# A change to a kernel

A Trainium2 kernel in Tile for eight cores. Each change is traced through the code before it is run; then its result is given, and at the end why.

## The inputs

From the reference program:

~~~python
kernel_name = 'mk_seq_postln_d1_jaxref_r4_702da6'
_drawn_inputs = setup_float32
def setup_float32(seed: int=0):
    np.random.seed(seed)
    _w = jnp.asarray
    def _L0_attn_setup():
        import jax, jax.numpy as jnp
        import numpy as np
        B, T, D = (4, 512, 256)
        def ste_sign(x):
            return jax.lax.stop_gradient(jnp.sign(x) - x) + x
        key = jax.random.key(0)
        kx, kq, kk, kv = jax.random.split(key, 4)
        return {'x': jax.random.normal(kx, (B, T, D), dtype=jnp.float32), 'bv_q': jax.random.normal(kq, (D,), dtype=jnp.float32) * 0.02, 'bv_k': jax.random.normal(kk, (D,), dtype=jnp.float32) * 0.02, 'bv_v': jax.random.normal(kv, (D,), dtype=jnp.float32) * 0.02}
    _L0_attn_in = _L0_attn_setup()
    def _L0_ffn_setup():
        import math
        import jax, jax.numpy as jnp
        import numpy as np
        CAPACITY_FACTOR = 1.25
        key = jax.random.key(0)
        ks = jax.random.split(key, 5)
        B, S, H, F, E = (4, 1024, 256, 256, 32)
        scale_in = 1.0 / math.sqrt(H)
        scale_mid = 1.0 / math.sqrt(F)
        return {'x': jax.random.normal(ks[0], (B, S, H), dtype=jnp.float32), 'w_router': jax.random.normal(ks[1], (H, E), dtype=jnp.float32) * scale_in, 'w_gate': jax.random.normal(ks[2], (E, H, F), dtype=jnp.float32) * scale_in, 'w_up': jax.random.normal(ks[3], (E, H, F), dtype=jnp.float32) * scale_in, 'w_down': jax.random.normal(ks[4], (E, F, H), dtype=jnp.float32) * scale_mid}
    _L0_ffn_in = _L0_ffn_setup()
    _d = {'L0_attn_x': _L0_attn_in['x'], 'L0_attn_bv_q': _L0_attn_in['bv_q'], 'L0_attn_bv_k': _L0_attn_in['bv_k'], 'L0_attn_bv_v': _L0_attn_in['bv_v'], 'L0_ffn_w_router': _L0_ffn_in['w_router'], 'L0_ffn_w_gate': _L0_ffn_in['w_gate'], 'L0_ffn_w_up': _L0_ffn_in['w_up'], 'L0_ffn_w_down': _L0_ffn_in['w_down']}
    _x0 = _d['L0_attn_x']
    _d['L0_attn_x'] = jax.random.normal(jax.random.fold_in(jax.random.key(0), 1), (4, 2048, 256), dtype=_x0.dtype)
    del _x0
    return _d
def setup_float32(seed=0):
    import zlib
    import numpy as np
    out = dict(_drawn_inputs(seed))
    spreads = {}
    factors = {}
    for name, (base, spread) in spreads.items():
        noise = np.random.default_rng([zlib.crc32(name.encode()), seed]).standard_normal(out[name].shape)
        drawn = base * np.exp(spread * noise) if base else spread * noise
        out[name] = jnp.asarray(drawn.astype(out[name].dtype))
    for name, factor in factors.items():
        out[name] = (out[name] * factor).astype(out[name].dtype)
    return out
def setup_inputs():
    return {k: jnp.asarray(v).astype(jnp.bfloat16) for k, v in setup_float32(0).items()}
~~~

## The kernel

This version passes the check below.

~~~python
from concourse import mybir
from concourse.libnrt import PhysicalAddress, get_dma_mask_from_physical, logical_to_physical_core_id
import concourse.bass as bass
G = [list(range(8))]
BF = mybir.dt.bfloat16
F16 = mybir.dt.float16
F32 = mybir.dt.float32
I32 = mybir.dt.int32
U32 = mybir.dt.uint32
ALU = mybir.AluOpType
AF = mybir.ActivationFunctionType
ET = mybir.EngineType
AX = mybir.AxisListType
EPS = 1e-5
MAGIC = 1.5 * 2.0**23
TINY = 2.0**-126
W = 52
NX = 9
NS = 512
NG = 2
ARMS = 512
CAP = 320.0
def input_shard_spec():
    return {"L0_attn_x": (("core_a", "core_b"), None, None)}
def kernel(tc, ins, outs):
    nc = tc.nc
    out = outs[0]
    x = ins["L0_attn_x"]
    bvq, bvk, bvv = ins["L0_attn_bv_q"], ins["L0_attn_bv_k"], ins["L0_attn_bv_v"]
    wr_d = ins["L0_ffn_w_router"]
    with (
        tc.sbuf_pool(name="keep", bufs=1) as keep,
        tc.psum_pool(name="ps", bufs=1) as ps,
    ):
        def bank_y(shape, dt, name):
            return ps.tile(shape, dt, name=name, tag="y", bufs=4)
        def bank_s(shape, dt, name):
            return ps.tile(shape, dt, name=name, tag="s", bufs=3)
        def bank_m(shape, dt, name):
            return ps.tile(shape, dt, name=name, tag="m", bufs=1)
        def kt(shape, dt, name):
            return keep.tile(shape, dt, name=name)
        wts = kt([128, 3, 32, 2, 256], BF, "wts")
        hb = kt([128, 8, 256], BF, "hb")
        logit = kt([128, 8, 32], F32, "logit")
        og = kt([128, 8, 2, 32], BF, "og")
        mx = kt([128, 8, 8], F32, "mx")
        mi = kt([128, 8, 8], U32, "mi")
        pk = kt([128, 40], F32, "pk")
        gpk = kt([128, 8, 40], F32, "gpk")
        slot = kt([128, 8], F32, "slot")
        ident = kt([128, 128], BF, "ident")
        identf = kt([16, 16], F32, "identf")
        ones = kt([128, 128], BF, "ones")
        ustr = kt([128, 128], BF, "ustr")
        usib = kt([128, 128], BF, "usib")
        dif = kt([128, 128], F32, "dif")
        maskb = kt([128, 192], BF, "maskb")
        iot8 = kt([128, 8], F32, "iot8")
        iotp = kt([128, 8], F32, "iotp")
        iot8h = kt([128, 8], F32, "iot8h")
        iote = kt([128, 32], F32, "iote")
        ioteu = kt([128, 32], U32, "ioteu")
        pidc = kt([128, 1], F32, "pidc")
        pc = kt([128, 1], F32, "pc")
        bc = kt([128, 1], F32, "bc")
        wcol = kt([128, 1], F32, "wcol")
        wc2 = kt([128, 1], F32, "wc2")
        sp = kt([128, 4], F32, "sp")
        io16 = kt([128, NS], F16, "io16")
        bef = kt([128, 8], F32, "bef")
        same = kt([128, 8], F32, "same")
        odd = kt([128, 8], F32, "odd")
        rsa = kt([128, 8], F32, "rsa")
        nba = kt([128, 8], F32, "nba")
        zero32 = kt([128, 32], F32, "zero32")
        wr = kt([128, 2, 32], BF, "wr")
        cq = kt([128, 2], F32, "cq")
        bvec = kt([128, 2, 2], BF, "bvec")
        early_cm = tc.sbuf_pool(name="early", bufs=1)
        early = early_cm.__enter__()
        xs = early.tile([128, 16, 256], BF, name="xs")
        vv = early.tile([128, 16, 256], BF, name="vv")
        st = early.tile([128, 2, 2048], BF, name="st")
        qt = early.tile([128, 2, 1024], BF, name="qt")
        mval = early.tile([128, 192], F32, name="mval")
        bvb = early.tile([128, 256], BF, name="bvb")
        xq = early.tile([128, 8, 256], BF, name="xq")
        man = tc.manual_schedule(engines={ET.PE, ET.Activation, ET.DVE, ET.Pool})
        man.__enter__()
        nc.scalar.dma_start(out=bvec[:, 0], in_=bvq[:].rearrange("(h p) -> p h", p=128))
        nc.scalar.dma_start(out=bvec[:, 1], in_=bvk[:].rearrange("(h p) -> p h", p=128))
        nc.gpsimd.dma_start(out=bvb[:], in_=bvv[:].rearrange("(o d) -> o d", o=1).to_broadcast([128, 256]))
        nc.vector.memset(ones[:], 1.0)
        warm = kt([128, 1], F32, "warm")
        nc.vector.memset(warm[:], 0.0)
        epsc = kt([128, 1], F32, "epsc")
        nc.vector.memset(epsc[:], EPS / 4)
        nc.sync.dma_start(out=wr[:], in_=wr_d[:].rearrange("(h p) e -> p h e", p=128))
        nc.scalar.activation(warm[:], warm[:], AF.Sigmoid)
        nc.gpsimd.iota(dif[:], pattern=[[1, 128]], base=0, channel_multiplier=-1, allow_small_or_imprecise_dtypes=True)
        nc.vector.tensor_scalar(ident[:], dif[:], 0.0, None, op0=ALU.is_equal)
        def load_x(c):
            nc.sync.dma_start(
                out=xs[:, 4 * c : 4 * c + 4],
                in_=x[0, 512 * c : 512 * c + 512].rearrange("(k p) d -> p k d", p=128),
            )
        for c in range(4):
            load_x(c)
        apar = nc.scalar.partition_id() & 1
        for c in range(2):
            nc.scalar.dma_start(
                out=xq[:, 4 * c : 4 * c + 4],
                in_=x[0].rearrange("(j a two) d -> two a j d", two=2, a=128)[bass.ds(apar, 1)].rearrange("o a j d -> (o a) j d")[:, 4 * c : 4 * c + 4],
            )
        for e4 in range(8):
            for m, nm in enumerate(("L0_ffn_w_gate", "L0_ffn_w_up", "L0_ffn_w_down")):
                nc.sync.dma_start(
                    out=wts[:, m, 4 * e4 : 4 * e4 + 4],
                    in_=ins[nm][4 * e4 : 4 * e4 + 4].rearrange("e (c p) f -> p e c f", p=128),
                )
        wu = bank_m([128, 128], F32, "wu")
        for _ in range(36):
            nc.tensor.matmul(wu[:], ones[:], ones[:], start=True, stop=True)
        ppid = nc.gpsimd.partition_id()
        vpar = nc.vector.partition_id() & 1
        def iota(t, pattern, mult, base=0):
            nc.gpsimd.iota(t, pattern=pattern, base=base, channel_multiplier=mult, allow_small_or_imprecise_dtypes=True)
        def sign_inplace(o, i, eng=nc.vector):
            eng.tensor_scalar(o, i, -TINY, TINY, op0=ALU.max, op1=ALU.min)
            eng.tensor_scalar(o, o, 1.0 / TINY, None, op0=ALU.mult)
        sgs, tps = {}, {}
        def prep_sign(c):
            sgs[c] = early.tile([128, 4, 256], BF, name="sg", bufs=2)
            sign_inplace(sgs[c][:], xs[:, 4 * c : 4 * c + 4])
        def prep_tr(c):
            tps[c] = [bank_s([128, 4, 128], BF, "tp") for _ in range(2)]
            for h in range(2):
                for k in range(4):
                    nc.tensor.transpose(tps[c][h][:, k], sgs[c][:, k, 128 * h : 128 * h + 128], ident[:])
                o = st[:, h, 512 * c : 512 * c + 512]
                i = tps[c][h][:].rearrange("p k t -> p (k t)")
                if h == 0:
                    nc.scalar.copy(o, i)
                else:
                    nc.vector.tensor_copy(o, i)
        def prep_q(c, h):
            o = qt[:, h, 256 * c : 256 * c + 256]
            par = apar if h == 0 and c < 2 else vpar
            i = st[:, h, 512 * c : 512 * c + 512].rearrange("p (i two) -> p two i", two=2)[:, bass.ds(par, 1)].rearrange("p o i -> p (o i)")
            if h == 0 and c < 2:
                nc.scalar.activation(o, i, AF.Copy, scale=cq[:, h : h + 1])
            else:
                nc.vector.tensor_scalar(o, i, cq[:, h : h + 1], None, op0=ALU.mult)
        def prep_v(c):
            for k in range(4):
                nc.gpsimd.tensor_tensor(vv[:, 4 * c + k], xs[:, 4 * c + k], bvb[:], op=ALU.mult)
        iota(iot8[:], [[1, 8]], 0)
        iota(iotp[:], [[0, 4], [1, 2]], 0)
        iota(mval[:], [[2, 192]], -1, base=-128)
        nc.gpsimd.tensor_copy(pidc[:], iot8[:, bass.ds(ppid, 1)])
        nc.gpsimd.tensor_copy(pc[:], iotp[:, bass.ds(ppid, 1)])
        nc.gpsimd.tensor_scalar(mval[:], mval[:], pc[:], 0.0, op0=ALU.add, op1=ALU.is_lt)
        nc.gpsimd.tensor_scalar(maskb[:], mval[:], -30000.0, None, op0=ALU.mult)
        sign_inplace(bvb[:], bvb[:], nc.gpsimd)
        nc.vector.memset(zero32[:], 0.0)
        nc.vector.tensor_scalar(ustr[:], dif[:], 0.0, None, op0=ALU.is_gt)
        nc.vector.tensor_scalar(identf[:], dif[0:16, 0:16], 0.0, None, op0=ALU.is_equal)
        prep_sign(0)
        prep_sign(1)
        sign_inplace(bvec[:], bvec[:])
        nc.vector.tensor_tensor(cq[:], bvec[:, 0], bvec[:, 1], op=ALU.mult)
        prep_tr(0)
        prep_q(0, 1)
        prep_tr(1)
        prep_q(0, 0)
        prep_q(1, 0)
        prep_q(1, 1)
        prep_v(0)
        prep_v(1)
        def consts():
            iota(iote[:], [[1, 32]], 0)
            iota(ioteu[:], [[1, 32]], 0)
            iota(wcol[:], [[1, 1]], 1)
            iota(sp[:], [[128, 4]], 1)
            iota(iot8h[:], [[1, 4], [0, 2]], 0)
            iota(io16[:], [[1, NS]], 0)
            for _ in range(11):
                yield
            nc.vector.tensor_scalar(wc2[:], wcol[:], -float(W), -float(W + NS), op0=ALU.mult, op1=ALU.add)
            nc.vector.tensor_scalar(bc[:], pidc[:], pc[:], 0.5, op0=ALU.subtract, op1=ALU.mult)
            nc.vector.tensor_scalar(usib[:], dif[:], pc[:], 0.0, op0=ALU.add, op1=ALU.is_gt)
            nc.vector.tensor_scalar(bef[:], iot8h[:], bc[:], None, op0=ALU.is_lt)
            nc.vector.tensor_scalar(same[:], iot8h[:], bc[:], None, op0=ALU.is_equal)
            nc.vector.tensor_scalar(odd[:], iot8[:], pidc[:], None, op0=ALU.not_equal)
            nc.vector.tensor_tensor(same[:], same[:], odd[:], op=ALU.mult)
        def rstd(mv, n, eps, y, nb):
            eng = nc.gpsimd
            v = keep.tile([128, n], F32, name=f"rv{n}", bufs=2)
            t = keep.tile([128, n], F32, name=f"rt{n}", bufs=2)
            nm = keep.tile([128, n], F32, name=f"rm{n}", bufs=2)
            eng.tensor_scalar(v[:], mv[:, :, 1], eps, None, op0=ALU.add)
            eng.tensor_scalar(nm[:], mv[:, :, 0], -1.0, None, op0=ALU.mult)
            eng.tensor_scalar(y.bitcast(I32), v[:].bitcast(I32), -0.5, 1597463007.0, op0=ALU.mult, op1=ALU.add)
            eng.tensor_scalar(v[:], v[:], -0.5, None, op0=ALU.mult)
            for _ in range(2):
                eng.tensor_tensor(t[:], y, y, op=ALU.mult)
                eng.tensor_tensor(t[:], t[:], v[:], op=ALU.mult)
                eng.tensor_scalar(t[:], t[:], 1.5, None, op0=ALU.add)
                eng.tensor_tensor(y, t[:], y, op=ALU.mult)
            eng.tensor_tensor(nb, nm[:], y, op=ALU.mult)
        def stats(src, mv):
            stt = keep.tile([128, 6], F32, name="bst", bufs=4)
            nc.vector.bn_stats(stt[:], src)
            nc.vector.bn_aggr(mv, stt[:])
        yts = {}
        mvs = {}
        ats = {}
        def qk(g, kb):
            base = 4 * g
            j0 = max(kb // 2, base)
            diag = kb // 2 >= base
            at = early.tile([128, 512], BF, name="at", bufs=4)
            n = 128 * (base + 4 - j0)
            q0 = 128 * j0
            sc = bank_s([128, 512], F32, "sc")
            for h in range(2):
                nc.tensor.matmul(
                    sc[:, 0:n], st[:, h, 128 * kb : 128 * kb + 128], qt[:, h, q0 : q0 + n],
                    start=h == 0, stop=(h == 1 and not diag),
                )
            if diag:
                m0 = 64 if kb % 2 == 0 else 0
                nc.tensor.matmul(sc[:, 0:128], ident[:], maskb[:, m0 : m0 + 128], start=False, stop=True)
            nc.scalar.activation(at[:, 0:n], sc[:, 0:n], AF.Sigmoid, scale=0.25)
            ats[g, kb] = at
        def av(g, kb):
            base = 4 * g
            j0 = max(kb // 2, base)
            if kb == 0:
                yts[g] = [bank_y([128, 2, 256], F32, "yacc") for _ in range(2)]
                mvs[g] = keep.tile([128, 4, 2], F32, name="mv1", bufs=2)
            yt, at = yts[g], ats[g, kb]
            for j in range(j0, base + 4):
                y = yt[(j - base) // 2]
                nc.tensor.matmul(
                    y[:, j % 2], at[:, 128 * (j - j0) : 128 * (j - j0) + 128], vv[:, kb],
                    start=kb == 0 and j % 2 == 0, stop=False, skip_group_check=True,
                )
                if kb == 2 * j + 1:
                    nc.tensor.matmul(y[:, j % 2], ident[:], xq[:, j], start=False, stop=True, skip_group_check=True)
            if kb % 4 == 3 and kb // 2 > base:
                stt = [keep.tile([128, 6], F32, name="bst", bufs=4) for _ in range(2)]
                for jj in range(2):
                    nc.vector.bn_stats(stt[jj][:], yt[(kb // 2 - base) // 2][:, jj])
                for jj in range(2):
                    nc.vector.bn_aggr(mvs[g][:, kb // 2 - base - 1 + jj], stt[jj][:])
        ga = kt([128, 8], F32, "ga")
        gate_ = [None]
        pjl = {}
        dl_ = []
        nos, ois, exs, xts, pts, yTs = {}, {}, {}, {}, {}, {}
        hts = {}
        def normal(g, pr):
            yt, mv = yts[g], mvs[g]
            c = slice(4 * g + 2 * pr, 4 * g + 2 * pr + 2)
            rstd(mv[:, 2 * pr : 2 * pr + 2], 2, EPS, rsa[:, c], nba[:, c])
            for _ in range({(0, 0): 12, (0, 1): 9, (1, 0): 8, (1, 1): 6}[g, pr]):
                yield
            for jj in range(2):
                j = 4 * g + 2 * pr + jj
                if g:
                    if jj:
                        yield
                        yield
                    nc.scalar.activation(hb[:, j], yt[pr][:, jj], AF.Identity, scale=rsa[:, j : j + 1], bias=nba[:, j : j + 1])
                else:
                    nc.vector.tensor_scalar(hb[:, j], yt[pr][:, jj], rsa[:, j : j + 1], nba[:, j : j + 1], op0=ALU.mult, op1=ALU.add)
            yield
        def center(g, pr):
            yt, mv = yts[g], mvs[g]
            if pr == 0:
                hts[g] = keep.tile([128, 4, 2, 128], BF, name="ht", bufs=1)
            ht = hts[g]
            ce = keep.tile([128, 2, 256], BF, name="ce", bufs=2)
            if g and pr:
                yield
            for jj in range(2):
                nc.vector.tensor_scalar(ce[:, jj], yt[pr][:, jj], mv[:, 2 * pr + jj, 0:1], None, op0=ALU.subtract)
                if g and pr and jj == 0:
                    yield
            for _ in range(3 if g and pr else 4):
                yield
            tpb = bank_m([128, 2, 2, 128], BF, "tpb")
            for jj in range(2):
                for h in range(2):
                    nc.tensor.transpose(tpb[:, jj, h], ce[:, jj, 128 * h : 128 * h + 128], ident[:])
            nc.vector.tensor_copy(ht[:, 2 * pr : 2 * pr + 2], tpb[:])
            yield
        def route(g):
            base = 4 * g
            js = slice(base, base + 4)
            ht = hts[g]
            for _ in range(1 + g):
                yield
            lg = bank_m([128, 4, 32], F32, "lg")
            for jj in range(4):
                for h in range(2):
                    nc.tensor.matmul(lg[:, jj], ht[:, jj, h], wr[:, h], start=h == 0, stop=h == 1)
            nc.vector.tensor_copy(logit[:, js], lg[:])
            yield
            for j in range(base, base + 4):
                nc.vector.max(mx[:, j], logit[:, j])
            if g:
                yield
            for j in range(base, base + 4):
                nc.vector.max_index(mi[:, j], mx[:, j], logit[:, j])
            if g:
                yield
            ib = ioteu[:].rearrange("p (o e) -> p o e", o=1).to_broadcast([128, 4, 32])
            mb = mi[:, js, 0:1].to_broadcast([128, 4, 32])
            nc.vector.tensor_tensor(og[:, js, 0], ib, mb, op=ALU.is_equal)
            nc.vector.tensor_tensor(og[:, js, 1], ib, mb, op=ALU.is_gt)
            yield
            yield
            rk = bank_m([128, 5, 2, 32], F32, "rk")
            for jj in range(4):
                j = base + jj
                nc.tensor.matmul(rk[:, 4], ones[:], og[:, j], start=jj == 0, stop=jj == 3, skip_group_check=True)
                nc.tensor.matmul(
                    rk[:, 0:4, 0], ones[:], og[:, j : j + 1, 1].to_broadcast([128, 4, 32]), start=False, stop=False, skip_group_check=True
                )
                if jj < 3:
                    nc.tensor.matmul(
                        rk[:, jj + 1 : 4, 0], ones[:], og[:, j : j + 1, 0].to_broadcast([128, 3 - jj, 32]), start=False, stop=False,
                        skip_group_check=True,
                    )
            nc.tensor.matmul(rk[:, 0:4, 0], ustr[:], og[:, js, 0], start=False, stop=True, skip_group_check=True)
            prod = keep.tile([128, 4, 32], F32, name="prod", bufs=2)
            nc.vector.tensor_tensor(prod[:], rk[:, 0:4, 0], og[:, js, 0], op=ALU.mult)
            nos[g] = no = keep.tile([128, 2, 32], F32, name=f"no{g}")
            nc.vector.tensor_copy(no[:], rk[:, 4])
            nc.vector.tensor_reduce(slot[:, js], prod[:], axis=AX.X, op=ALU.add)
            ois[g] = oi = keep.tile([1, 32], I32, name=f"oi{g}")
            nc.vector.tensor_copy(oi[:], no[0:1, 1])
            yield
        def dispatch(g):
            base = 4 * g
            xt = keep.tile([128, 2, NS + W], BF, name=f"xt{g}", tag="xy", bufs=3)
            nc.gpsimd.memset(xt[:, :, NS:], 0.0)
            pjs = []
            for jj in range(4):
                pj = keep.tile([128, NS], BF, name="pj", bufs=8)
                nc.vector.tensor_scalar(pj[:], io16[:], slot[:, base + jj : base + jj + 1], None, op0=ALU.is_equal)
                pjs.append(pj)
                if jj % 2:
                    yield
            if g:
                dl_.append(1)
                yield
                yield
            pjl[g] = pjs
            xp = [bank_y([128, 512], F32, "xp") for _ in range(2)]
            for jj in range(4):
                for h in range(2):
                    nc.tensor.matmul(xp[h][:], hb[:, base + jj, 128 * h : 128 * h + 128], pjs[jj][:], start=jj == 0, stop=jj == 3)
            nc.vector.tensor_copy(xt[:, 0, 0:NS], xp[0][:])
            if g:
                yield
            nc.scalar.copy(xt[:, 1, 0:NS], xp[1][:])
            xts[g] = xt
            yield
        def extras(g):
            no = nos[g]
            def col(name):
                return keep.tile([128, 32], F32, name=name, bufs=2)
            cnt, off = no[:, 0], no[:, 1]
            t0, nx, ei, ee, s0, s1, vvv = (col(n) for n in ("t0", "nx", "ei", "ee", "s0", "s1", "vvv"))
            es = keep.tile([128, 2], F32, name="es", bufs=2)
            nc.vector.tensor_scalar(t0[:], cnt, 1.0 / W, -(W + 1.0) / (2.0 * W), op0=ALU.mult, op1=ALU.add)
            nc.vector.tensor_scalar(t0[:], t0[:], MAGIC, None, op0=ALU.add)
            yield
            nc.vector.tensor_scalar(nx[:], t0[:], MAGIC, 0.0, op0=ALU.subtract, op1=ALU.max)
            nc.vector.tensor_tensor_scan(ei[:], nx[:], zero32[:], 0.0, op0=ALU.add, op1=ALU.add)
            yield
            nc.vector.tensor_tensor(ee[:], ei[:], nx[:], op=ALU.subtract)
            nc.vector.tensor_scalar(s0[:], ee[:], wcol[:], None, op0=ALU.is_le)
            yield
            nc.vector.scalar_tensor_tensor(s1[:], ei[:], wcol[:], s0[:], op0=ALU.is_gt, op1=ALU.mult)
            nc.vector.scalar_tensor_tensor(t0[:], s1[:], 1.0, iote[:], op0=ALU.mult, op1=ALU.mult, accum_out=es[:, 0:1])
            yield
            nc.vector.tensor_tensor(vvv[:], cnt, off, op=ALU.add)
            nc.vector.scalar_tensor_tensor(vvv[:], ee[:], float(W), vvv[:], op0=ALU.mult, op1=ALU.add)
            yield
            nc.vector.scalar_tensor_tensor(t0[:], vvv[:], wc2[:], s1[:], op0=ALU.add, op1=ALU.mult, accum_out=es[:, 1:2])
            nc.vector.tensor_scalar(es[:, 1:2], es[:, 1:2], float(NS), None, op0=ALU.add)
            for _ in range(6 if g else 4):
                yield
            exp_ = bank_m([1, 2, 16], F32, "exp")
            for q in range(2):
                nc.tensor.matmul(exp_[:, q], es[0:16, q : q + 1], identf[:], start=True, stop=True)
            ex = keep.tile([1, 2, 16], I32, name=f"ex{g}")
            nc.vector.tensor_copy(ex[:], exp_[:])
            exs[g] = ex
        def unsort_prep(g):
            base = 4 * g
            js = slice(base, base + 4)
            hl = keep.tile([128, 2, 4], BF, name="hl", bufs=2)
            nc.vector.tensor_copy(hl[:, 0], slot[:, js])
            nc.vector.tensor_tensor(hl[:, 1], slot[:, js], hl[:, 0], op=ALU.subtract)
            yield
            yield
            srow = keep.tile([128, NS], F16, name="srow", bufs=1)
            sr = (bank_m if g else bank_s)([128, 4, 128], F32, "sr")
            for k in range(4):
                for q in range(2):
                    nc.tensor.matmul(
                        sr[:, k], hl[:, q, k : k + 1].to_broadcast([128, 128]), ident[:], start=q == 0, stop=q == 1
                    )
            nc.scalar.copy(srow[:], sr[:].rearrange("p a b -> p (a b)"))
            pt = late.tile([128, 4, NS], BF, name=f"pt{g}")
            for k in range(4):
                if g:
                    yield
                (nc.vector if g else nc.gpsimd).tensor_scalar(pt[:, k], srow[:], sp[:, k : k + 1], None, op0=ALU.is_equal)
            pts[g] = pt
        why = "window starts are prefix sums of token counts, at most 512; experts are at most 31"
        def gate_up(xt, pair):
            m = len(pair)
            gp = bank_s([128, 2, 4, W], F32, "gp")
            for s, (w, o) in enumerate(pair):
                for k in range(2):
                    for f in range(4):
                        nc.tensor.matmul(
                            gp[:, s, f], w[:, f // 2, k, (f % 2) * 128 : (f % 2) * 128 + 128],
                            xt[:, k, bass.ds(o, W)], start=k == 0 and f == 0 and s == 0, stop=k == 1 and f == 3 and s == m - 1,
                            skip_group_check=True,
                        )
            sl = keep.tile([128, 2, 2, W], BF, name="sl", bufs=3)
            hm = keep.tile([128, 2, 2, W], BF, name="hm", bufs=4)
            nc.scalar.activation(sl[:, 0:m], gp[:, 0:m, 0:2], AF.Silu)
            nc.vector.tensor_tensor(hm[:, 0:m], sl[:, 0:m], gp[:, 0:m, 2:4], op=ALU.mult)
            return hm
        def down(g, yT, pair, hm):
            yp = bank_y([128, 2, 2, W], F32, "yp")
            for s, (w, o) in enumerate(pair):
                for hh in range(2):
                    for k in range(2):
                        nc.tensor.matmul(
                            yp[:, s, hh], w[:, 2, k, 128 * hh : 128 * hh + 128], hm[:, s, k],
                            start=k == 0, stop=k == 1,
                        )
            for s, (w, o) in enumerate(pair):
                if g and turn[0] % 2:
                    nc.vector.tensor_copy(yT[:, :, bass.ds(o, W)], yp[:, s])
                else:
                    nc.scalar.copy(yT[:, :, bass.ds(o, W)], yp[:, s])
            turn[0] += 1
        turn = [0]
        pend = []
        def drain():
            g, p, hm = pend.pop(0)
            down(g, yTs[g], p, hm)
        def ffn(g):
            xt, oi = xts[g], ois[g]
            yTs[g] = yT = keep.tile([128, 2, NS + W], BF, name=f"yT{g}", tag="xy", bufs=3)
            fetched = []
            def step(pair, lag=3):
                pend.append((g, pair, gate_up(xt, pair)))
                while len(pend) > lag:
                    drain()
            ws = [keep.tile([128, 3, 2, 256], BF, name="wx", bufs=NX) for _ in range(NX)]
            def fetch():
                es_ = nc.values_load_multi_w_load_instructions(
                    exs[g][0:1, 0, 0:NX], engines=[ET.SP], min_val=0, max_val=31, skip_runtime_bounds_check_because=why
                )[1]
                for i in range(NX):
                    for m, nm in enumerate(("L0_ffn_w_gate", "L0_ffn_w_up", "L0_ffn_w_down")):
                        nc.sync.dma_start(
                            out=ws[i][:, m], in_=ins[nm][bass.ds(es_[i], 1)].rearrange("o (c p) f -> p (o c) f", p=128)
                        )
            for grp in range(4):
                _, os_ = nc.values_load_multi_w_load_instructions(
                    oi[0:1, 8 * grp : 8 * grp + 8], engines=[ET.PE, ET.Activation] + [ET.DVE] * g, min_val=0, max_val=NS,
                    skip_runtime_bounds_check_because=why,
                )
                for q in range(4):
                    step([(wts[:, :, 8 * grp + 2 * q + i], os_[2 * q + i]) for i in range(2)])
                    if g in exs and not fetched:
                        fetched.append(1)
                        fetch()
                    yield
            assert fetched
            _, os_ = nc.values_load_multi_w_load_instructions(
                exs[g][0:1, 1, 0:NX], engines=[ET.PE, ET.Activation] + [ET.DVE] * g, min_val=0, max_val=NS,
                skip_runtime_bounds_check_because=why,
            )
            if g == 0:
                while 1 not in xts:
                    yield
            for q in range((NX + 1) // 2):
                step([(ws[i], os_[i]) for i in range(2 * q, min(NX, 2 * q + 2))], (3, 3, 2, 2, 1)[q] if g else 3)
                yield
            while g and pend:
                drain()
            if g:
                ffn_done.append(1)
        def gates():
            dl = late.tile([128, 8, 32], F32, name="dl")
            nc.gpsimd.tensor_tensor(dl[:], logit[:], mx[:, :, 0:1].to_broadcast([128, 8, 32]), op=ALU.subtract)
            nc.gpsimd.tensor_tensor(dl[:], dl[:], rsa[:].rearrange("p (j o) -> p j o", o=1).to_broadcast([128, 8, 32]), op=ALU.mult)
            while not dl_:
                yield
            nc.scalar.activation(dl[:], dl[:], AF.Exp)
            nc.scalar.activation(warm[:], warm[:], AF.Silu)
            for _ in range(3):
                yield
            zs = late.tile([128, 8], F32, name="zs")
            gate = late.tile([128, 8], F32, name="gate")
            nc.vector.tensor_reduce(zs[:], dl[:], axis=AX.X, op=ALU.add)
            nc.vector.reciprocal(gate[:], zs[:])
            nc.vector.tensor_scalar(gate[:], gate[:], 0.5, None, op0=ALU.mult)
            gate_[0] = gate
            yield
        def exchange():
            nc.vector.tensor_tensor(pk[:, 8:40], nos[0][:, 0], nos[1][:, 0], op=ALU.add)
            nc.vector.tensor_copy(pk[:, 0:8], mi[:, :, 0])
            with tc.collective(replica_groups=G, shared_outs=[gpk[:]], sems=1) as cc:
                (r1,) = cc.sems
                inc = cc.remote_dma_broadcast_einops(gpk[:], pk[:], remote_sem=r1, repeat="R p f -> S p R f")
                cc.wait_inc(r1, inc, acquire=[gpk[:]])
        ohs_ = []
        def others():
            tb = late.tile([128, 32, 8], F32, name="tb", tag="tb")
            cb = late.tile([128, 32], F32, name="cb")
            ts_ = late.tile([128, 8, 8], F32, name="ts")
            sidx = late.tile([128, 8, 1], F32, name="sidx")
            ohs = late.tile([128, 8, 32], BF, name="ohs")
            nc.gpsimd.tensor_tensor(
                ts_[:], gpk[:, :, 0:8].rearrange("p r j -> p j r"), same[:].rearrange("p (o r) -> p o r", o=1).to_broadcast([128, 8, 8]), op=ALU.mult
            )
            nc.gpsimd.tensor_tensor(
                tb[:], gpk[:, :, 8:40].rearrange("p r e -> p e r"), bef[:].rearrange("p (o r) -> p o r", o=1).to_broadcast([128, 32, 8]), op=ALU.mult
            )
            for _ in range(2):
                yield
            nc.vector.tensor_reduce(sidx[:, :, 0], ts_[:], axis=AX.X, op=ALU.add)
            yield
            nc.vector.tensor_tensor(
                ohs[:], iote[:].rearrange("p (o e) -> p o e", o=1).to_broadcast([128, 8, 32]), sidx[:].to_broadcast([128, 8, 32]), op=ALU.is_equal
            )
            yield
            nc.vector.tensor_reduce(cb[:], tb[:], axis=AX.X, op=ALU.add)
            ohs_.extend((ohs, cb))
            yield
        def capacity():
            while len(ohs_) < 2:
                yield
            ohs, cb = ohs_
            yield
            yield
            r2 = bank_s([128, 8, 32], F32, "r2")
            nc.tensor.matmul(r2[:], ustr[:], og[:, :, 0], start=True, stop=False, skip_group_check=True)
            nc.tensor.matmul(r2[:], usib[:], ohs[:], start=False, stop=False, skip_group_check=True)
            for j in range(7):
                for q, o_ in enumerate((og[:, j : j + 1, 0], ohs[:, j : j + 1])):
                    nc.tensor.matmul(
                        r2[:, j + 1 :], ones[:], o_.to_broadcast([128, 7 - j, 32]), start=False, stop=(j == 6 and q == 1),
                        skip_group_check=True,
                    )
            pr8 = late.tile([128, 8, 32], F32, name="pr8", tag="tb")
            nc.vector.tensor_tensor(
                pr8[:], r2[:], cb[:].rearrange("p (o e) -> p o e", o=1).to_broadcast([128, 8, 32]), op=ALU.add
            )
            yield
            nc.vector.tensor_tensor(pr8[:], pr8[:], og[:, :, 0], op=ALU.mult)
            yield
            pos = late.tile([128, 8], F32, name="pos")
            nc.vector.tensor_reduce(pos[:], pr8[:], axis=AX.X, op=ALU.add)
            yield
            while gate_[0] is None:
                yield
            gate = gate_[0]
            nc.vector.scalar_tensor_tensor(ga[:], pos[:], CAP, gate[:], op0=ALU.is_lt, op1=ALU.mult)
            gates_done.append(1)
            yield from gate_slots(0)
            yield from gate_slots(1)
        gates_done = []
        gss = {}
        def gate_slots(g):
            pjs = pjl[g]
            js = slice(4 * g, 4 * g + 4)
            gh = late.tile([128, 2, 4], BF, name="gh", bufs=2)
            nc.vector.tensor_copy(gh[:, 0], ga[:, js])
            nc.vector.tensor_tensor(gh[:, 1], ga[:, js], gh[:, 0], op=ALU.subtract)
            yield
            yield
            gp_ = bank_m([128, 4, 2], F32, "gs")
            for k in range(4):
                for t in range(4):
                    nc.tensor.matmul(gp_[:, k], pjs[t][:, 128 * k : 128 * k + 128], gh[:, :, t], start=t == 0, stop=t == 3)
            gs = late.tile([128, 4], F32, name="gs", bufs=2)
            nc.vector.tensor_reduce(gs[:], gp_[:], axis=AX.X, op=ALU.add)
            gss[g] = gs
            yield
        def finish(g):
            base = 4 * g
            while g not in pts or g not in gss or (g and not ffn_done) or any(p[0] == g for p in pend):
                yield
            yT, pt, gs = yTs[g], pts[g], gss[g]
            ys = late.tile([128, 4, 256], BF, name="ys", bufs=1)
            for h2 in range(2):
                tq = bank_m([128, 2, 2, 128], BF, "tq") if h2 == 0 else bank_s([128, 2, 2, 128], BF, "tq")
                for k in range(2):
                    for h in range(2):
                        nc.tensor.transpose(tq[:, k, h], yT[:, h, 128 * (2 * h2 + k) : 128 * (2 * h2 + k) + 128], ident[:])
                for k in range(2):
                    kk = 2 * h2 + k
                    o, i, a = ys[:, kk], tq[:, k].rearrange("p h t -> p (h t)"), gs[:, kk : kk + 1]
                    if h2 == 0:
                        nc.vector.tensor_scalar(o, i, a, None, op0=ALU.mult)
                    else:
                        nc.scalar.activation(o, i, AF.Copy, scale=a)
            if g:
                nc.scalar.activation(warm[:], warm[:], AF.Sqrt)
                wu = bank_s([128, 128], F32, "wu2")
                for _ in range(10):
                    nc.tensor.matmul(wu[:], ones[:], ones[:], start=True, stop=True)
            yield
            yield
            mv = late.tile([128, 4, 2], F32, name="mv2", bufs=2)
            rs = late.tile([128, 4], F32, name="rs2", bufs=2)
            nb = late.tile([128, 4], F32, name="nb2", bufs=2)
            fin = [keep.tile([128, 2, 256], BF, name=f"fin{g}{pr}") for pr in range(2)]
            def back(zp, t):
                nc.tensor.matmul(zp, ident[:], hb[:, base + t], start=True, stop=False)
                for k in range(4):
                    nc.tensor.matmul(zp, pt[:, k, 128 * t : 128 * t + 128], ys[:, k], start=False, stop=k == 3)
            def stat2(pr, src):
                stt = [keep.tile([128, 6], F32, name="bst", bufs=4) for _ in range(2)]
                for i in range(2):
                    nc.vector.bn_stats(stt[i][:], src[i])
                for i in range(2):
                    nc.vector.bn_aggr(mv[:, 2 * pr + i], stt[i][:])
            if g == 0:
                zk = keep.tile([128, 2, 256], F32, name="zk", tag="ht", bufs=1)
                zs = []
                for pr in range(2):
                    while pr and not (1 in exs and 1 in pts and 1 in gss):
                        yield
                    zb = bank_m([128, 2, 256], F32, "zp")
                    for i in range(2):
                        back(zb[:, i], 2 * pr + i)
                    if pr == 0:
                        nc.scalar.copy(zk[:], zb[:])
                        zb = zk
                    zs += [zb[:, i] for i in range(2)]
                    yield
                    if pr:
                        stat2(0, zs)
                        yield
                        stat2(1, zs[2:])
                rstd(mv, 4, EPS / 4, rs[:], nb[:])
                for _ in range(6):
                    yield
                for t in range(4):
                    nc.scalar.activation(fin[t // 2][:, t % 2], zs[t], AF.Identity, scale=rs[:, t : t + 1], bias=nb[:, t : t + 1])
                    if t % 2:
                        send(t // 2, fin[t // 2])
                        yield
                return
            for pr in range(2):
                c = slice(2 * pr, 2 * pr + 2)
                zs = [bank_y([128, 256], F32, "zp")[:] for _ in range(2)]
                for i in range(2):
                    back(zs[i], 2 * pr + i)
                stat2(pr, zs)
                nc.scalar.activation(rs[:, c], mv[:, c, 1], AF.Sqrt, bias=epsc[:])
                nc.vector.reciprocal(rs[:, c], rs[:, c])
                nc.vector.scalar_tensor_tensor(nb[:, c], mv[:, c, 0], -1.0, rs[:, c], op0=ALU.mult, op1=ALU.mult)
                for i in range(2):
                    t = 2 * pr + i
                    if i:
                        nc.vector.tensor_scalar(fin[pr][:, i], zs[i], rs[:, t : t + 1], nb[:, t : t + 1], op0=ALU.mult, op1=ALU.add)
                    else:
                        nc.scalar.activation(fin[pr][:, i], zs[i], AF.Identity, scale=rs[:, t : t + 1], bias=nb[:, t : t + 1])
                send(2 + pr, fin[pr])
        ffn_done = []
        ags = []
        def send(pc_, fin):
            ag = ags[pc_]
            for arm in tc.SwitchCoreId([ET.Pool], n=ARMS):
                rank, root = arm.logical % 8, arm.logical - arm.logical % 8
                phys = [logical_to_physical_core_id(root + r, arm.node_id_4, trn_type="TRN2") for r in range(8)]
                assert phys[rank] == arm.pa.phys
                if rank == 0:
                    if pc_ == 0:
                        cc.wait_entry_barrier(synchronizes=[a[:] for a in ags])
                    n = sum(bin(get_dma_mask_from_physical(p, phys[0])).count("1") for p in phys[1:])
                    cc.wait_inc(cc.sems[pc_], n, acquire=[ag[:]])
                else:
                    to = PhysicalAddress.from_phys(phys[0])
                    cc.remote_dma(
                        ag[:, rank - 1], fin[:], remote_sem=cc.sems[pc_], pid=to.pnc, routing_id=arm.pa.rid,
                        dma_engine_mask=get_dma_mask_from_physical(phys[rank], phys[0]),
                    )
            for r in range(8):
                nc.sync.dma_start(
                    out=out[r // 2, 512 * pc_ : 512 * pc_ + 512].rearrange("(j a two) d -> two a j d", two=2, a=128)[r % 2],
                    in_=ag[:, r - 1] if r else fin[:],
                )
        def chain(*gens):
            for gen in gens:
                yield from gen
        def call(f, *a):
            f(*a)
            yield
        items = [(0, kb) for kb in range(8)] + [(1, kb) for kb in range(16)]
        later = {1: (prep_sign, 2), 2: (prep_tr, 2), 3: (prep_sign, 3), 4: (prep_tr, 3)}
        def both(*gens):
            gens = list(gens)
            while gens:
                for gen in list(gens):
                    if next(gen, gens) is gens:
                        gens.remove(gen)
                yield
        def after(n, gen):
            for _ in range(n):
                yield
            yield from gen
        active = []
        def advance():
            for gen in list(active):
                if next(gen, active) is active:
                    active.remove(gen)
        for n in range(len(items) + 2):
            if n < len(items):
                qk(*items[n])
            if n >= 2:
                av(*items[n - 2])
                g, kb = items[n - 2]
                if kb == 8 * g + 3:
                    active.append(center(g, 0))
                    active.append(normal(g, 0))
                if kb == 8 * g + 7:
                    active.append(normal(g, 1))
                    if g == 0:
                        active.append(chain(center(0, 1), route(0), both(dispatch(0), extras(0))))
            if n in later:
                f, c = later[n]
                f(c)
                if f is prep_tr:
                    prep_v(c)
                    prep_q(c, 0)
                    prep_q(c, 1)
            if n == 5:
                active.append(consts())
            if n < len(items) + 1:
                advance()
        nc.scalar.activation(warm[:], warm[:], AF.Silu)
        active.append(chain(center(1, 1), route(1), both(gates(), chain(call(exchange), after(2, others())), after(1, dispatch(1)), after(1, extras(1)))))
        early_cm.__exit__(None, None, None)
        late_cm = tc.sbuf_pool(name="late", bufs=1)
        late = late_cm.__enter__()
        for i in range(4):
            ag = late.tile([128, 7, 2, 256], BF, name=f"ag{i}")
            ags.append(ag)
        active.append(capacity())
        active.append(after(3, unsort_prep(0)))
        advance()
        while 0 not in xts:
            advance()
        for n, _ in enumerate(ffn(0)):
            advance()
            if 18 <= n < 22:
                nc.gpsimd.memset(ags[n - 18][:].bitcast(F32), 0.0)
        while 1 not in xts:
            advance()
        ccm = tc.collective(replica_groups=G, shared_outs=[a[:] for a in ags], sems=4)
        cc = ccm.__enter__()
        active.append(chain(finish(0), finish(1)))
        active.append(after(2, unsort_prep(1)))
        for _ in ffn(1):
            advance()
        while active:
            advance()
        ccm.__exit__(None, None, None)
        man.__exit__(None, None, None)
        late_cm.__exit__(None, None, None)
~~~

## The check

Each version is built for the chip and then run in the instruction-level simulator with its race detector on. The run must end, and the outputs must be finite and agree with the reference within bounds. A version can fail by a data race, a semaphore race, a deadlock, NaN or inf, wrong values, a read of memory that it has not written, or a refusal by the build. The simulator fills memory that was never written with NaN and refuses most reads of bytes that still belong to an earlier tile. Tile gives a tile its slot at its first write; tiles of one tag take their slots in the order in which the code first writes them, while other ready work may be reordered; a deadlock over slots is found when the kernel is built. The race detector takes semaphore waits and drains, with what follows from them, as order. Queue order serves between TensorE's matmuls and transposes, except in the row-tile case below; on another engine it does not order a compute instruction's write after an earlier compute instruction's read, whatever the distance. It also counts as data races, when nothing orders them, two engines on one PSUM bank and 32-partition quadrant, reads included; two matmuls from different row tiles of one tiling mode into one bank and quadrant; and two Pool instructions in which different Q7 cores both read or both write the same 16 partitions, the cores being counted from each operand's start partition. A wait on an engine's compute instruction covers its earlier compute instructions. Most reads of SBUF or PSUM bytes last written under another tensor's name are refused, padding included.

## Change 1, to the kernel above

~~~diff
--- before.py
+++ after.py
@@ -16,6 +16,7 @@
 TINY = 2.0**-126
 W = 52
 NX = 9
+NX0 = 4
 NS = 512
 NG = 2
 ARMS = 512
@@ -336,7 +337,7 @@
                         skip_group_check=True,
                     )
             nc.tensor.matmul(rk[:, 0:4, 0], ustr[:], og[:, js, 0], start=False, stop=True, skip_group_check=True)
-            prod = keep.tile([128, 4, 32], F32, name="prod", bufs=2)
+            prod = keep.tile([128, 4, 32], F32, name="prod", bufs=1)
             nc.vector.tensor_tensor(prod[:], rk[:, 0:4, 0], og[:, js, 0], op=ALU.mult)
             nos[g] = no = keep.tile([128, 2, 32], F32, name=f"no{g}")
             nc.vector.tensor_copy(no[:], rk[:, 4])
@@ -401,6 +402,7 @@
                 nc.tensor.matmul(exp_[:, q], es[0:16, q : q + 1], identf[:], start=True, stop=True)
             ex = keep.tile([1, 2, 16], I32, name=f"ex{g}")
             nc.vector.tensor_copy(ex[:], exp_[:])
+            nc.vector.tensor_scalar(ex[:, 0, 15:16], ei[0:1, 31:32], float(NX0), None, op0=ALU.is_gt)
             exs[g] = ex
         def unsort_prep(g):
             base = 4 * g
@@ -425,9 +427,9 @@
                 (nc.vector if g else nc.gpsimd).tensor_scalar(pt[:, k], srow[:], sp[:, k : k + 1], None, op0=ALU.is_equal)
             pts[g] = pt
         why = "window starts are prefix sums of token counts, at most 512; experts are at most 31"
-        def gate_up(xt, pair):
+        def gate_up(xt, pair, spill=""):
             m = len(pair)
-            gp = bank_s([128, 2, 4, W], F32, "gp")
+            gp = (bank_y if spill else bank_s)([128, 2, 4, W], F32, "gp")
             for s, (w, o) in enumerate(pair):
                 for k in range(2):
                     for f in range(4):
@@ -436,8 +438,8 @@
                             xt[:, k, bass.ds(o, W)], start=k == 0 and f == 0 and s == 0, stop=k == 1 and f == 3 and s == m - 1,
                             skip_group_check=True,
                         )
-            sl = keep.tile([128, 2, 2, W], BF, name="sl", bufs=3)
-            hm = keep.tile([128, 2, 2, W], BF, name="hm", bufs=4)
+            sl = keep.tile([128, 2, 2, W], BF, name="sl" + spill, bufs=1 if spill else 3)
+            hm = keep.tile([128, 2, 2, W], BF, name="hm" + spill, bufs=1 if spill else 4)
             nc.scalar.activation(sl[:, 0:m], gp[:, 0:m, 0:2], AF.Silu)
             nc.vector.tensor_tensor(hm[:, 0:m], sl[:, 0:m], gp[:, 0:m, 2:4], op=ALU.mult)
             return hm
@@ -474,11 +476,20 @@
                 es_ = nc.values_load_multi_w_load_instructions(
                     exs[g][0:1, 0, 0:NX], engines=[ET.SP], min_val=0, max_val=31, skip_runtime_bounds_check_because=why
                 )[1]
-                for i in range(NX):
+                def load(i):
                     for m, nm in enumerate(("L0_ffn_w_gate", "L0_ffn_w_up", "L0_ffn_w_down")):
                         nc.sync.dma_start(
                             out=ws[i][:, m], in_=ins[nm][bass.ds(es_[i], 1)].rearrange("o (c p) f -> p (o c) f", p=128)
                         )
+                for i in range(NX0):
+                    load(i)
+                more = nc.values_load_multi_w_load_instructions(
+                    exs[g][0:1, 0, 15:16], engines=[ET.SP], min_val=0, max_val=1, skip_runtime_bounds_check_because=why
+                )[1][0]
+                for arm in tc.Switch({ET.SP: more}, 2):
+                    if arm:
+                        for i in range(NX0, NX):
+                            load(i)
             for grp in range(4):
                 _, os_ = nc.values_load_multi_w_load_instructions(
                     oi[0:1, 8 * grp : 8 * grp + 8], engines=[ET.PE, ET.Activation] + [ET.DVE] * g, min_val=0, max_val=NS,
@@ -498,9 +509,18 @@
             if g == 0:
                 while 1 not in xts:
                     yield
-            for q in range((NX + 1) // 2):
-                step([(ws[i], os_[i]) for i in range(2 * q, min(NX, 2 * q + 2))], (3, 3, 2, 2, 1)[q] if g else 3)
-                yield
+            for q in range(NX0 // 2):
+                step([(ws[i], os_[i]) for i in range(2 * q, 2 * q + 2)], 3 - g * q)
+                yield
+            more = nc.values_load_multi_w_load_instructions(
+                exs[g][0:1, 0, 15:16], engines=[ET.PE, ET.Activation, ET.DVE], min_val=0, max_val=1,
+                skip_runtime_bounds_check_because=why,
+            )[1][0]
+            for arm in tc.Switch({e: more for e in (ET.PE, ET.Activation, ET.DVE)}, 2):
+                if arm:
+                    for i in range(NX0, NX, 2):
+                        pair = [(ws[k], os_[k]) for k in range(i, min(NX, i + 2))]
+                        down(g, yT, pair, gate_up(xt, pair, "x"))
             while g and pend:
                 drain()
             if g:
~~~

### Trace

1. The hunks in order.
- `NX0 = 4` is new.
- `prod` goes from two slots to one.
- A DVE `tensor_scalar` writes a flag to `ex[:, 0, 15:16]`.
- `gate_up` gains `spill`: `gp` then comes from PSUM tag `y`, and `sl`/`hm` become `slx`/`hmx` with one slot each.
- `fetch` loads experts 0..3 always and 4..8 inside a `tc.Switch` on SP.
- The extras tail of `ffn` runs two steps always, with lags 3 and `3 - g`, and then a `tc.Switch` on PE, Activation and DVE covering windows 4..8.

2. `prod`, one slot. It is written in `route(g)` by `tensor_tensor` and read by `tensor_reduce(slot[:, js], prod[:], ...)`. route(0) finishes before route(1) starts. The second write waits for the first tile's release, and that reader is an earlier DVE instruction, so there is no cycle.

3. Space is tight, so it is added in bytes, padded to 32.
- Fixed `keep` tiles, `wts` 98304 through `ga` 32: 110560.
- Rotating `keep` tiles: rstd 384, `bst` 128, `mv1` 64, `ht` 2048, `ce` 2048, `prod` 512, `no` 512, `oi` 256, `xy` 6816, `pj` 8192, seven columns 1792, `es` 64, `ex` 256, `hl` 64, `srow` 1024, `sl` 1248, `hm` 1664, `slx`+`hmx` 832, `wx` 27648, `fin` 4096. Sum 59648.
- `keep` is therefore 170208.
- `early` is 42240. `late` is 42304 (`pt` 8192, `ag` 28672, `ys` 2048, `dl` and `tb` 1024 each, small tiles 1344).
- Maximum: 212512. The Trainium skill, on SBUF, gives about 208 KiB usable, about 212,800. It fits with about 300 left. With two `prod` slots it would be 213024, over by about 200, so the `prod` hunk pays for the new tiles.

4. Flag. `ei` is an inclusive scan of `nx` along 32 experts, so `ei[0, 31]` is the total number of extra windows. The counts come from a `ones` matmul, so partition 0 holds the same value as the rest. `is_gt` 4.0 gives 1.0 or 0.0, written as int32 1 or 0, within `min_val=0, max_val=1`. One fp32 SBUF input and an SBUF output on DVE are legal. Does it destroy a needed word? Index 15 of row 0 is an expert number, and only `0:NX` = 0..8 is read. Could it land before `tensor_copy(ex[:], exp_[:])`? The copy is earlier on DVE and both writes hit the same tile, so Tile tracks the write after write. `exs[g] = ex` follows both in code, and every load of the flag word reads the bytes it writes, so each of those waits for the flag write. `ei` has two slots for two calls of `extras`, so its longer life costs nothing.

5. Are windows 4..8 idle when the flag is 0? For column p, `s1` is 1 where `ee <= p < ei`. With total at most 4, columns 4..8 select nothing: expert 0, start `NS` = 512. The old code then wrote only `yT[:, :, 512:564]`, from the zeroed pad of `xt`. `finish` transposes columns 0..511 only. Skipping these windows changes no column that `finish` reads. With total 5 or more, both Switches take arm 1, since both read the same word.

6. Who writes `ws[i]` before its reads? i = 0..3: unconditional `load(i)`, read by the two unconditional steps. i = 4..8: loaded in SP's arm, read in PE's arm under the same flag. `for i in range(4, 9, 2)` gives pairs (4,5), (6,7), (8), the last with m = 1. `sl[:, 0:m]`, `hm[:, 0:m]` and `gp[:, 0:m]` stay within written bytes, and `down` loops over one s. `stop` falls at `s == m - 1`.

7. Ordering of `yT` writes for g = 0. At the Switch, `pend` holds main pair (30, 31) and two extras pairs, whose `down` comes after the arm. Can a late main window overwrite a good extra? Extra starts are `off + cnt - W*(p - ee + 1)`, so an extra ends inside its own expert's tokens. Main window 30 spills at most to `off_31 + 51`, which main 31 rewrites with correct values. Main 31's spill beyond its count is at 512 and above. For g = 1, two extras pairs remain and all mains have drained. The values agree in either order, and the accesses to the single `yT` tile are tracked by Tile.

8. PSUM tag `y`. Spill `gp` is 2·4·52·4 = 1664 bytes, one bank of 2048. Within the arm: gp, yp, gp, yp, gp, yp over four slots. `gp` frees after the Silu and the DVE multiply, which precede `down` in code; `yp` frees after its copy. Is an older `y` tile stuck? For g = 0, `while 1 not in xts` precedes the tail, so both `xp` pairs have been copied; older `yp` copies are issued before the Switch. The undrained entries have no `yp` yet. For g = 1 the `zp` users come after `ffn_done`. No slot cycle appears. `hmx`, one slot: pair 2's write needs pair 1's `down`, issued earlier. Pending `hm` stays at most four.

9. Registers by engine. PE and ACT use `os_` in the arm. For g = 0 `down` always takes `nc.scalar.copy`, needing no DVE offset. For g = 1 `[ET.DVE] * g` supplies DVE. `more` is loaded on all three Switch engines, and on SP for the other Switch. No `yield` lies inside an arm, so no other generator's work is captured.

10. Semaphores across an untaken arm. If g = 0 skips its arm, the g = 1 loads that reuse the slots of its `ws[4..8]` wait on the release of tiles whose writer and readers sat in skipped arms. Balancing of those counts belongs to Tile's Switch, whose inner lines are not printed. Tile generates all semaphores, and the kernel writes none by hand here. SP being outside the manual engines leaves its order to the scheduler, where a conditional moves as one unit. Nothing printed breaks this.

11. Remaining places: `turn` advances at build time only, choosing an engine and not a value. The lag change is harmless, since `while g and pend: drain()` follows the arm. After the g = 0 arm, entries left in `pend` drain during ffn(1), and `finish(0)` waits until no entry with g = 0 remains.

12. No fault is certain. The riskiest new access is PE reading `ws[4..8]` inside its arm while SP loads them in another; the shared word written by `is_gt` closes it. Residual doubt lies in the Switch's semaphore balance and the margin of about 300 bytes. The forecast is a pass.

Verdict before the run: it passes the check (chance of passing: 77 in 100).

### Result

The version passed the check.

## Why change 1 passed

A near version deadlocked:

~~~text
concourse.bass_interp.DeadlockException: Deadlock detected!
Tile hm_1651 (needed by I-1632, BassTileSwitchBlock from kernel.py::519) is waiting for a slot of tag 'hm' (without tag= or offset=, a tile's tag is its name) of pool 'keep' (bufs=4); only 3 of that tag's slots are held (by hm_1482, hm_1573, hm_1612), but this control-flow block can't start until as many are free as its body uses.
If the tiles on a line above must be live at the same time, raise bufs= for their tag or give some of them another tag.
Core 0, ins I-1736, InstTensorLoad from kernel.py::494 deadlocked waiting for instruction I-1632, BassTileSwitchBlock from kernel.py::519 to start in instruction I-1736
[cut]
~~~

From that version to this one:

~~~diff
--- before.py
+++ after.py
@@ -338,5 +338,5 @@
                     )
             nc.tensor.matmul(rk[:, 0:4, 0], ustr[:], og[:, js, 0], start=False, stop=True, skip_group_check=True)
-            prod = keep.tile([128, 4, 32], F32, name="prod", bufs=2)
+            prod = keep.tile([128, 4, 32], F32, name="prod", bufs=1)
             nc.vector.tensor_tensor(prod[:], rk[:, 0:4, 0], og[:, js, 0], op=ALU.mult)
             nos[g] = no = keep.tile([128, 2, 32], F32, name=f"no{g}")
@@ -428,7 +428,7 @@
             pts[g] = pt
         why = "window starts are prefix sums of token counts, at most 512; experts are at most 31"
-        def gate_up(xt, pair):
+        def gate_up(xt, pair, spill=""):
             m = len(pair)
-            gp = bank_s([128, 2, 4, W], F32, "gp")
+            gp = (bank_y if spill else bank_s)([128, 2, 4, W], F32, "gp")
             for s, (w, o) in enumerate(pair):
                 for k in range(2):
@@ -439,6 +439,6 @@
                             skip_group_check=True,
                         )
-            sl = keep.tile([128, 2, 2, W], BF, name="sl", bufs=3)
-            hm = keep.tile([128, 2, 2, W], BF, name="hm", bufs=4)
+            sl = keep.tile([128, 2, 2, W], BF, name="sl" + spill, bufs=1 if spill else 3)
+            hm = keep.tile([128, 2, 2, W], BF, name="hm" + spill, bufs=1 if spill else 4)
             nc.scalar.activation(sl[:, 0:m], gp[:, 0:m, 0:2], AF.Silu)
             nc.vector.tensor_tensor(hm[:, 0:m], sl[:, 0:m], gp[:, 0:m, 2:4], op=ALU.mult)
@@ -521,5 +521,5 @@
                     for i in range(NX0, NX, 2):
                         pair = [(ws[k], os_[k]) for k in range(i, min(NX, i + 2))]
-                        down(g, yT, pair, gate_up(xt, pair))
+                        down(g, yT, pair, gate_up(xt, pair, "x"))
             while g and pend:
                 drain()
~~~

The place that could most easily break is the start of the PE/Activation/DVE Switch in `ffn(0)`. At lag 3, `pend` there holds three entries: main pair (30, 31) and two extras pairs. Each keeps one `hm` tile until its `down`, which the code issues only after the block.

The rule comes from the message: the block "can't start until as many are free as its body uses". In the near version the arm called `gate_up(xt, pair)` and drew `hm` from the same four slots. Three were held, one was free, and the body wrote three `hm` tiles. The block waited for slots that only later `down` calls could free. The three holders fit `g` = 0, so likely that Switch.

Here `gate_up(xt, pair, "x")` names the arm's tile `"hm" + spill`, so `hmx` has its own slot that no pending entry holds. `slx` is separate likewise. The arm's `gp` moves to tag `y`. At the block no pending entry has a `yp` yet, earlier `yp` tiles have their copies issued before, and both `xp` banks are copied before the tail. The run does not show whether moving `gp` was itself needed.

The new slots cost 832 bytes. With `prod` at one slot the total is 212512, under about 212,800; with two it would be 213024.

On a chip. No chip run of this version is shown, and a pass in the simulator leaves that open.

The trace in hindsight. The forecast was right. Step 8 decided it, but only in part: it followed slot rotation inside the arm ("over four slots") and asked whether older `y` tiles were stuck, yet never applied the rule that the whole block waits for free slots before it starts. Step 7's count of three pending entries for `g` = 0 was the needed fact; it was not tied to the separate `hmx` tag. Step 3's byte sums recount correctly. The pass settles the margin of about 300 bytes for this build and step 10's doubt about Switch semaphores, which rested on unprinted lines, for this simulator run only; whether the run took arm 0 or arm 1 is not printed.

To carry over. When work that uses a rotating tag moves into a Tile Switch, count that tag's slots held by pending work whose release is issued after the block, against what the body needs before it may start. A tag of its own for the body removes that conflict, provided its bytes still fit.
